# A change to a kernel

A Trainium2 kernel in raw Bass for eight cores. Each change is traced through the code before it is run; then its result is given, and at the end why.

## The inputs

From the reference program:

~~~python
kernel_name = 'mk_audio_tower_d1_tok_audfeat512_r4_d1e34b'
~~~

The reference program's inputs, by name, type and shape, before any split over the cores:

~~~text
x: float32 [32, 256, 23]
L0_tok_W: float32 [128, 115]
L0_tok_b: float32 [128]
L0_tok_gamma: float32 [128]
L0_tok_beta: float32 [128]
L0_attn_W_dq: float32 [128, 64]
L0_attn_W_uq: float32 [64, 128]
L0_attn_W_qr: float32 [64, 16]
L0_attn_W_dkv: float32 [128, 85]
L0_attn_W_ukv: float32 [85, 256]
L0_attn_W_kr: float32 [128, 16]
L0_attn_W_o: float32 [128, 128]
L0_attn_q_ln_g: float32 [64]
L0_attn_q_ln_b: float32 [64]
L0_attn_kv_ln_g: float32 [85]
L0_attn_kv_ln_b: float32 [85]
L0_ffn_gw1: float32 [128, 64]
L0_ffn_gb1: float32 [64]
L0_ffn_gw2: float32 [64, 8]
L0_ffn_gb2: float32 [8]
L0_ffn_we1: float32 [8, 128, 256]
L0_ffn_be1: float32 [8, 256]
L0_ffn_we2: float32 [8, 256, 128]
L0_ffn_be2: float32 [8, 128]
~~~

## The kernel

This version passes the check below. Parts that the changes do not touch are left out, as marked.

~~~python
from contextlib import ExitStack
import numpy as np
import concourse.bass as bass
from concourse import mybir
F32 = mybir.dt.float32
F32R = mybir.dt.float32r
BF16 = mybir.dt.bfloat16
ALU = mybir.AluOpType
ACT = mybir.ActivationFunctionType
AX = mybir.AxisListType
CORES = 8
B_ALL, T_IN, D_IN = 32, 256, 23
B = B_ALL // CORES
CTX = 5
T = T_IN - (CTX - 1)
TILE = T // 2
K_IN = CTX * D_IN
K_PAD = 120
D = 128
N_TOK = B * T
CH = 2 * T
N_CH = N_TOK // CH
CONV_CH = B_ALL * T // CH
CT = CH // TILE
HEADS, DH, R = 8, 16, 2
DQ = DH + R
Q_PROJ, KV_PROJ = D // 2, 2 * D // 3
ROT = HEADS * R
EXPERTS, HID = 8, 256
EPS = 1e-5
SCALE = float(1.0 / np.sqrt(np.float32(DQ)))
STACK = 3 * DQ
SLOT = 64
PROJ_W = 3 * D + 4 * ROT
STAT_W = D + Q_PROJ + KV_PROJ + 1
FRAME_PARTS = (1, 1, 2, 3, 3, 3, 3)
RING = 3
FOLD = 10
W_PIECES = 8
UNITS = N_CH * EXPERTS
ACTS = 8
WIDE = 256
GROUPS = ((0, 1), (1, B))
WARM = (8, 5, 8, 3, 8, 11, 6, 8, 8, 4)
BUSY = {"slots": 1, "stack": 0, "maxima": 2, "masked": 0, "values": 1, "row": 3}
PREPARED = 10
PACK = (("wdq", D, Q_PROJ), ("wdkv", D, KV_PROJ + 1), ("wkr", D, 2 * ROT), ("wo_t", D, D), ("eye", 128, 128),
        ("centre", D, D), ("wq_raw", Q_PROJ, D + 2 * ROT), ("wk_raw", KV_PROJ, 2 * D), ("q_gb", Q_PROJ, 2),
        ("kv_gb", KV_PROJ, 2))
FFN_PACK = (("be1", D, 2 * EXPERTS), ("be2", D, EXPERTS), ("gw1", D, 64), ("gb1", 64, 1), ("gw2", 65, EXPERTS))
TOKEN_PACK = (("trig", TILE, 2 * 4 * ROT), ("rank", TILE, EXPERTS))
R_EXP, R_DIFF, R_END = 2, 13, 24
def width(pack):
    return sum(cols for _, _, cols in pack)
# ... lines 55 to 63 left out
def build(nc, A, out):
    ctx = ExitStack()
    with ctx:
        def sb(name, shape, dt=F32, where=ctx):
            return where.enter_context(nc.sbuf_tensor(name, shape, dt))
        def sem(name):
            return ctx.enter_context(nc.semaphore(name))
# ... lines 71 to 155 left out
        W, F, K = columns(pack, PACK), columns(ffn_pack, FFN_PACK), columns(token_pack, TOKEN_PACK)
# ... lines 157 to 163 left out
        ps = ctx.enter_context(nc.psum_tensor("ps", [128, 8, 512], F32))
        def bank(k, rows, cols, at=0):
            return ps[0:rows, k, at:at + cols]
        def spread_bank(n):
            return BC + (n % 2 if n > EXPERTS else 0)
        TR = 0
        Y = (0, 4, 0, 0)
        S, P, M0, M1 = 2, 4, 6, 7
        G = (0, 1)
        BC, UP = 0, 2
        def score_bank(b, k):
            return TR if (b, k) == (B - 1, 1) else S
        def score_t_bank(b, k):
            return {(B - 2, 1): TR, (B - 1, 0): S, (B - 1, 2): S}.get((b, k), P)
        DOWN = (6, 7)
        OUT = ((M0, 0), (M0, 0), (M1, 256), (M1, 256))
# ... lines 180 to 195 left out
        def relu_out(c):
            return relu_own[:, c * CH:c * CH + CH] if c < N_CH else relu_other[c % RING][:, :]
        def group_tiles(g):
            return slice(2 * GROUPS[g][0], 2 * GROUPS[g][1])
        def group(x, g):
            return x[:, GROUPS[g][0] * T:GROUPS[g][1] * T]
        def chunk(x, c):
            return x[:, c * CH:c * CH + CH]
# ... lines 204 to 233 left out
        def _(pool):
# ... lines 235 to 267 left out
                step(pool.tensor_scalar(wq_g[:, :], wq_raw, q_gb[:, 0:1], None, ALU.mult))
                step(pool.tensor_scalar(wk_g[:, :], wk_raw, kv_gb[:, 0:1], None, ALU.mult))
                assert done == PREPARED
            prepare()
            def split_weights(k):
                if k == 0:
                    pool.wait_ge(s_raw1, 16)
                n = EXPERTS * HID // W_PIECES
                cols = slice(k * n, k * n + n)
                pool.tensor_copy(w1_hi[:, cols], w1_raw[:, cols]).then_inc(s_wsplit, 1)
                pool.wait_ge(s_wsplit, 2 * k + 1)
                pool.tensor_tensor(w1_lo[:, cols], w1_raw[:, cols], w1_hi[:, cols].bitcast(F32), ALU.subtract)\
                    .then_inc(s_wsplit, 1)
            def rotate(b):
                q = b % 2
                pool.wait_ge(s_scaled, 2 * b + 2)
                ra = rope[q][:, :, :, :, :].rearrange("p t s a r -> p (t s a r)")
                pool.tensor_tensor(ra, ra, trig, ALU.mult).then_inc(s_pool, 1)
                pool.wait_ge(s_pool, b + 1)
                rr = rope[q][:, :, :, :, :].rearrange("p t s a (h r) -> p (t s) a h r", r=R)
                pool.tensor_tensor(x_tok[q][:, :, :, :, DH:].rearrange("p t s h r -> p (t s) h r"),
                                   rr[:, :, 0], rr[:, :, 1], ALU.add).then_inc(s_rope, 1)
            def causal(b, parts):
                p = b % 2
                for k in parts:
                    units, t = ((2, p1[p][:, :, :, :]), (4, p0[p][:, 0:2, :, 0:TILE]), (6, p0[p][:, 2:4, :, 0:TILE]))[k]
                    wait(pool, s_masked, 3 * b + k)
                    pool.wait_ge(s_exp, 6 * b + units)
                    pool.tensor_tensor(held[:, 0:1], held[:, 1:2], held[:, 1:2], ALU.mult)
                    v = t.rearrange("p a b q -> p (a b) q")
                    pool.affine_select(out=v, in_=v, compare_op=ALU.is_ge, fill=0.0, base=0,
                                       pattern=[[0, v.shape[1]], [1, TILE]], channel_multiplier=-1)\
                        .then_inc(s_masked, 1)
            def gate_power(c):
                pool.wait_ge(s_var2, c + 1)
                pool.tensor_tensor(st2[:, 1, :], st2[:, 3, :], half4[:, :], ALU.pow).then_inc(s_pow, 1)
            for k in range(2):
                split_weights(k)
            pool.wait_ge(s_bn, CONV_CH + 2)
            pool.tensor_scalar(group(h, 1), group(relu_own, 1), vecs[:, 8:9], vecs[:, 9:10], ALU.mult, ALU.add)\
                .then_inc(s_normed1, 1)
            pool.wait_ge(s_normed1, 1)
            pool.wait_ge(s_hs_hi, 2)
            pool.tensor_tensor(group(hs_lo, 1), group(h, 1), group(hs_hi, 1).bitcast(F32), ALU.subtract)\
                .then_inc(s_hs_lo1, 1)
            split_weights(2)
            pool.wait_ge(s_token, 16)
            rotate(0)
            for k in range(3, 6):
                split_weights(k)
            rotate(1)
            for k in range(6, W_PIECES):
                split_weights(k)
            pool.wait_ge(s_ffn_in, 16)
            pool.tensor_copy(gw1_hi[:, :], gw1).then_inc(s_gsplit, 1)
            pool.wait_ge(s_gsplit, 1)
            pool.tensor_tensor(gw1_lo[:, :], gw1, gw1_hi[:, :].bitcast(F32), ALU.subtract).then_inc(s_gsplit, 1)
            pool.memset(be2_two[:, 2 * EXPERTS:], 0.0)
            pool.tensor_copy(be2_two[:, 0:2 * EXPERTS].rearrange("p (a e) -> p a e", a=2),
                             be2.rearrange("p (a e) -> p a e", a=1).to_broadcast([D, 2, EXPERTS])).then_inc(s_be2, 1)
            for i in range(1, B):
                if i + 1 < B:
                    rotate(i + 1)
                if i >= 2:
                    causal(i - 2, (2,))
                causal(i - 1, (0, 1))
            causal(B - 2, (2,))
            causal(B - 1, (0, 1))
            gate_power(0)
            causal(B - 1, (2,))
            gate_power(1)
        @block.scalar
        def _(act):
            act.dma_start(conv_in[:, :], A["conv_in"]).then_inc(s_conv_in, 16)
            act.dma_start(pack[:, :], A["pack"]).then_inc(s_pack, 16)
            act.wait_ge(s_cell, 2)
            act.activation(warm[:, 0:1], cell[0:TILE, 1:2], ACT.Sqrt)
            act.wait_ge(s_conv_in, 16)
            for c in range(CONV_CH):
                act.wait_ge(s_conv, c + 1)
                if c >= N_CH + RING:
                    act.wait_ge(s_bn, c - RING + 1)
                act.activation(relu_out(c), bank(c % 4, D, CH), ACT.Relu, bias=conv_bias).then_inc(s_relu, 1)
                if c == 4:
                    act.wait_ge(s_pack, 16)
                    act.wait_ge(s_pool_c, 1)
                    act.activation(bq_wide[:, :], ones[0:Q_PROJ, :], ACT.Identity, scale=q_gb[:, 1:2])\
                        .then_inc(s_wide, 1)
                    act.activation(bkv_wide[:, :], ones[0:KV_PROJ, :], ACT.Identity, scale=kv_gb[:, 1:2])\
                        .then_inc(s_wide, 1)
            act.wait_ge(s_fold, 2)
            act.activation(stat_hi[:, :], bank(4, D, STAT_W), ACT.Identity).then_inc(s_fold_hi, 1)
            act.wait_ge(s_fold, 3)
            act.activation(proj_hi[:, :], bank(5, D, PROJ_W), ACT.Identity).then_inc(s_fold_hi, 1)
            act.wait_ge(s_bn, CONV_CH + 1)
            act.activation(vecs[:, 10:11], vecs[:, 3:4], ACT.Sqrt).then_inc(s_root, 1)
            act.wait_ge(s_bn, CONV_CH + 2)
            for g in range(len(GROUPS)):
                act.activation(group(hs_hi, g), group(relu_own, g), ACT.Identity, scale=vecs[:, 8:9],
                               bias=vecs[:, 9:10]).then_inc(s_hs_hi, 1)
            def square(g):
                act.wait_ge(s_stat, g + 1)
                tiles = group_tiles(g)
                act.activation(squares[:, tiles, :], ps[0:TILE, tiles, 0:STAT_W], ACT.Square).then_inc(s_square, 1)
            def token_root(g):
                act.wait_ge(s_varis, g + 1)
                tiles = group_tiles(g)
                act.activation(sums[:, :, tiles], varis[:, :, tiles], ACT.Sqrt).then_inc(s_root, 1)
            def slots_high(b):
                x, sl = x_tok[b % 2], slots[b % 2]
                act.wait_ge(s_rope, b + 1)
                act.wait_ge(s_x, 4 * (b + 1))
                wait(act, s_tr, 4 * (b - 1))
                if b == 0:
                    act.wait_ge(s_pool_c, 3 + 4 + B)
                act.activation(sl[:, :, :, :, 0:DQ].rearrange("p t s h d -> p (t s h) d"),
                               x[:, :, :, :, :].rearrange("p t s h d -> p (t s h) d"), ACT.Identity)\
                    .then_inc(s_slot_hi, 1)
                for side in range(2):
                    at = DQ * (1 + side)
                    act.activation(sl[:, :, side, :, at:at + DQ], x[:, :, side, :, :], ACT.Identity)\
                        .then_inc(s_slot_hi, 1)
            def move_stack(b, k):
                act.wait_ge(s_tr, 4 * b + 2 * k + 1)
                wait(act, s_st, 6 * (b - 2))
                act.activation(stack[b % 3][:, 1 - k, :, 0:TILE],
                               bank(TR, 2 * SLOT, 4 * TILE).rearrange("p (a b) -> p a b", a=4), ACT.Identity)\
                    .then_inc(s_tr_act, 1)
            def max_out(b):
                act.wait_ge(s_mt, b + 1)
                wait(act, s_m_dma[b % 2], 32 * (b // 2))
                act.activation(neg_max_t[b % 2][:, :], bank(S, HEADS, T), ACT.Identity).then_inc(s_mt_out, 1)
            def exp(b, u):
                half, k = u % 2, u // 2
                act.wait_ge(s_st, 6 * b + u + 1)
                if u == 0:
                    wait(act, s_pv, b - 1)
                dst = p1[b % 2][:, :, half, :] if k == 0 else p0[b % 2][:, 2 * k - 2:2 * k, half, :]
                src = bank(score_t_bank(b, k) + half, TILE, 4 * TILE if k == 0 else 2 * WIDE)\
                    .rearrange("p (a b) -> p a b", a=4 if k == 0 else 2)[:, :, 0:TILE if k == 0 else T]
                act.activation(dst, src, ACT.Exp, scale=SCALE).then_inc(s_exp, 1)
            def values_out(b):
                act.wait_ge(s_pv, b + 1)
                wait(act, s_ot, b)
                act.activation(o_sb[:, :, :], bank(M0, D, 2 * T).rearrange("p (a b) -> p a b", a=2), ACT.Identity)\
                    .then_inc(s_o_out, 1)
            def feat_out(b):
                act.wait_ge(s_nt, b + 1)
                wait(act, s_wo, b)
                act.activation(o_feat[:, :], bank(M1, D, T), ACT.Identity).then_inc(s_nt_out, 1)
            def gate_square(c):
                act.wait_ge(s_cen, c + 1)
                act.activation(sq2[:, :, :], bank(G[c], TILE, 4 * D).rearrange("p (a b) -> p a b", a=4), ACT.Square,
                               scale=float(D ** -0.5)).then_inc(s_sq2, 1)
            def gate_high(c):
                act.wait_ge(s_xt, c + 1)
                act.activation(chunk(xh, c), bank(G[c], D, CH), ACT.Identity).then_inc(s_xh, 1)
            def gate_relu(c):
                act.wait_ge(s_gate, c + 1)
                wait(act, s_logit, c)
                act.activation(gh[0:64, :], bank(G[c], 64, CH), ACT.Relu, bias=gb1).then_inc(s_gh, 1)
            def router_exp(c):
                act.wait_ge(s_router, R_END * c + R_EXP)
                act.activation(rt[0][:, :, :], rt[1][:, :, :], ACT.Exp).then_inc(s_rexp, 1)
            def router_tanh(c):
                act.wait_ge(s_router, R_END * c + R_DIFF)
                act.activation(rs[:, 4, :], rs[:, 3, :], ACT.Tanh, scale=0.5).then_inc(s_rexp, 1)
            def combine_out(c):
                act.wait_ge(s_ct, c + 1)
                act.activation(comb_t[c][:, :], bank(G[c], D, CH), ACT.Identity).then_inc(s_ct_out, 1)
            square(0)
            token_root(0)
            slots_high(0)
            square(1)
            move_stack(0, 0)
            move_stack(0, 1)
            token_root(1)
            act.activation(warm[:, 1:2], cell[0:TILE, 0:1], ACT.Exp)
            act.wait_ge(s_pick, 16)
            act.wait_ge(s_blank, 1)
            for i in range(B - 1):
                slots_high(i + 1)
                if i >= 2:
                    values_out(i - 2)
                if i == 0:
                    act.activation(pick[0:2 * EXPERTS, :, :], pick_raw[:, :, :], ACT.Identity).then_inc(s_picked, 1)
                move_stack(i + 1, 0)
                if i >= 1:
                    exp(i - 1, 0)
                    exp(i - 1, 1)
                move_stack(i + 1, 1)
                if i >= 1:
                    exp(i - 1, 2)
                if i >= 2:
                    feat_out(i - 2)
                if i >= 1:
                    exp(i - 1, 3)
                max_out(i)
                if i >= 1:
                    exp(i - 1, 4)
                    exp(i - 1, 5)
            z = B - 1
            values_out(z - 2)
            exp(z - 1, 0)
            exp(z - 1, 1)
            exp(z - 1, 2)
            exp(z - 1, 3)
            max_out(z)
            exp(z - 1, 4)
            exp(z - 1, 5)
            feat_out(z - 2)
            exp(z, 0)
            exp(z, 1)
            exp(z, 2)
            exp(z, 3)
            gate_square(0)
            exp(z, 4)
            exp(z, 5)
            gate_high(0)
            values_out(z - 1)
            gate_relu(0)
            feat_out(z - 1)
            router_exp(0)
            act.activation(warm[:, 0:1], cell[0:TILE, 0:1], ACT.Gelu)
            def gelu(n):
                e, p = n % EXPERTS, n % ACTS
                wait(act, s_down, n - ACTS + 1)
                for half in range(2):
                    act.wait_ge(s_up, 2 * n + half + 1)
                    act.activation(act_f[p][:, half, :], bank(UP + 2 * (n % 2) + half, D, CH), ACT.Gelu,
                                   bias=be1[:, 2 * e + half:2 * e + half + 1]).then_inc(s_gelu, 1)
            gelu(0)
            router_tanh(0)
            gelu(1)
            values_out(z)
            gelu(2)
            combine_out(0)
            gelu(3)
            feat_out(z)
            gelu(4)
            gelu(5)
            gate_square(1)
            gelu(6)
            gate_high(1)
            gelu(7)
            gate_relu(1)
            router_exp(1)
            for n in range(8, UNITS):
                gelu(n)
                if n == 9:
                    router_tanh(1)
                if n == 11:
                    combine_out(1)
        @block.vector
        def _(dve):
            V = nc.vector
            count = {}
            def link(ins, s=s_prep):
                count[s] = count.get(s, 0) + 1
                ins.then_inc(s, 1)
                dve.wait_ge(s, count[s])
            def newton(v, r, w, s):
                link(V.tensor_tensor(w, r, r, ALU.mult), s)
                link(V.scalar_tensor_tensor(w, w, -0.5, v, op0=ALU.mult, op1=ALU.mult), s)
                link(V.scalar_tensor_tensor(r, w, 1.5, r, op0=ALU.add, op1=ALU.mult), s)
            V.memset(idle[:, :], 0.0).then_inc(s_idle, 1)
            dve.wait_ge(s_cell, 1)
            blank = cell[:, 0:1].rearrange("p (a b) -> p a b", a=1)
            V.tensor_copy(pick[:, :, :], blank.to_broadcast([D, EXPERTS, D])).then_inc(s_blank, 1)
            V.tensor_copy(cat[:, :, 2 * EXPERTS:], blank[0:TILE].to_broadcast([TILE, CT, D - 2 * EXPERTS]))\
                .then_inc(s_blank, 1)
            dve.wait_ge(s_cell, 1)
            for x in stack_mem:
                V.tensor_copy(x[:, 8 * T:], cell[:, 0:1].to_broadcast([128, WIDE - T])).then_inc(s_blank, 1)
            dve.wait_ge(s_pack, 16)
            V.tensor_reduce(vecs[:, 11:12], wdq, AX.X, ALU.add).then_inc(s_rowsum, 1)
            V.tensor_reduce(vecs[:, 13:14], wdkv[:, 0:KV_PROJ], AX.X, ALU.add).then_inc(s_rowsum, 1)
            for c in range(CONV_CH):
                dve.wait_ge(s_relu, c + 1)
                V.bn_stats(bn[:, c, :], relu_out(c)).then_inc(s_bn, 1)
                if c == FOLD + 1:
                    dve.wait_ge(s_fold, 1)
                    V.tensor_copy(yq_t[:, :], bank(6, Q_PROJ, D)).then_inc(s_fold_lo, 1)
                    V.tensor_copy(yk_t[:, :], bank(6, KV_PROJ, D, D)).then_inc(s_fold_lo, 1)
                if c == FOLD + 2:
                    V.tensor_copy(eye_r[:, :], eye[0:TILE, 0:TILE]).then_inc(s_fold_lo, 1)
            dve.wait_ge(s_bn, CONV_CH)
            link(V.bn_aggr(bn_mv[:, :], bn[:, :, :].rearrange("p a b -> p (a b)")))
            mean, var = bn_mv[:, 0:1], bn_mv[:, 1:2]
            v, r, w, gr, neg = (vecs[:, k:k + 1] for k in (3, 4, 5, 6, 7))
            V.tensor_scalar(v, var, EPS, None, ALU.add).then_inc(s_bn, 1)
            V.tensor_scalar(neg, mean, -1.0, None, ALU.mult).then_inc(s_prep, 1)
            count[s_prep] += 1
            dve.wait_ge(s_fold_hi, 1)
            V.tensor_tensor(stat_lo[:, :], bank(4, D, STAT_W), stat_hi[:, :].bitcast(F32), ALU.subtract)\
                .then_inc(s_fold_lo, 1)
            dve.wait_ge(s_root, 1)
            link(V.reciprocal(r, vecs[:, 10:11]))
            V.tensor_tensor(gr, r, gamma, ALU.mult).then_inc(s_prep, 1)
            count[s_prep] += 1
            link(V.tensor_tensor(w, r, r, ALU.mult))
            link(V.scalar_tensor_tensor(w, w, -0.5, v, op0=ALU.mult, op1=ALU.mult))
            link(V.scalar_tensor_tensor(vecs[:, 8:9], w, 1.5, gr, op0=ALU.add, op1=ALU.mult))
            V.scalar_tensor_tensor(vecs[:, 9:10], vecs[:, 8:9], neg, beta, op0=ALU.mult, op1=ALU.add).then_inc(s_bn, 1)
            dve.wait_ge(s_bn, CONV_CH + 2)
            def token_sums(g):
# ... lines 574 to 632 left out
            def neg_maximum(b, u):
                half, k = u % 2, u // 2
                dve.wait_ge(s_score, 6 * b + u + 1)
                if u == 0:
                    wait(dve, s_mt, b - 1)
                dst = neg_max[b % 2][:, 0, half, :] if k == 0 else neg_max[b % 2][:, 1, half, 2 * k - 2:2 * k]
                src = bank(score_bank(b, k) + half, TILE, 4 * TILE if k == 0 else 2 * WIDE)\
                    .rearrange("p (a b) -> p a b", a=4 if k == 0 else 2)[:, :, 0:TILE if k == 0 else T]
                V.tensor_reduce(dst, src, AX.X, ALU.max, negate=True).then_inc(s_max, 1)
            def normalise(b):
                dve.wait_ge(s_ot, b + 1)
                wait(dve, s_nt, b)
                o = bank(M1, TILE, 512).rearrange("p (a c) -> p a c", c=32)
                V.reciprocal(o_rec[:, :, :], o[:, :, DH:DH + 1]).then_inc(s_rec, 1)
                dve.wait_ge(s_rec, b + 1)
                V.tensor_tensor(o_tok[:, :, :].rearrange("p t (a d) -> p (t a) d", d=DH), o[:, :, 0:DH],
                                o_rec[:, :, :].to_broadcast([TILE, 16, DH]), ALU.mult).then_inc(s_o_norm, 1)
            def residual(b):
                dve.wait_ge(s_wo, b + 1)
                hb = h[:, b * T:(b + 1) * T]
                V.scalar_tensor_tensor(hb, bank(OUT[b][0], D, T, OUT[b][1]), o_bias[:, :], hb, op0=ALU.add, op1=ALU.add)\
                    .then_inc(s_resid, 1)
            def gate_var(c):
                dve.wait_ge(s_sq2, c + 1)
                V.tensor_reduce(st2[:, 0, :], sq2[:, :, :], AX.X, ALU.add).then_inc(s_chain2, 1)
                dve.wait_ge(s_chain2, 4 * c + 1)
                V.tensor_scalar(st2[:, 3, :], st2[:, 0, :], EPS, None, ALU.add).then_inc(s_var2, 1)
            def gate_rstd(c):
                r, w, v = (st2[:, k, :] for k in (1, 2, 3))
                dve.wait_ge(s_pow, c + 1)
                V.tensor_tensor(w, r, r, ALU.mult).then_inc(s_chain2, 1)
                dve.wait_ge(s_chain2, 4 * c + 2)
                V.scalar_tensor_tensor(w, w, -0.5, v, op0=ALU.mult, op1=ALU.mult).then_inc(s_chain2, 1)
                dve.wait_ge(s_chain2, 4 * c + 3)
                V.scalar_tensor_tensor(r, w, 1.5, r, op0=ALU.add, op1=ALU.mult).then_inc(s_chain2, 1)
            def gate_norm(c):
                dve.wait_ge(s_chain2, 4 * c + 4)
                wait(dve, s_xt, c)
                V.tensor_tensor(xn[:, :, :], bank(G[c], TILE, 4 * D).rearrange("p (a b) -> p a b", a=4),
                                st2[:, 1, :].rearrange("p (a b) -> p a b", b=1).to_broadcast([TILE, CT, D]),
                                ALU.mult).then_inc(s_xn, 1)
            def gate_low(c):
                dve.wait_ge(s_xh, c + 1)
                V.tensor_tensor(chunk(xl, c), bank(G[c], D, CH), chunk(xh, c).bitcast(F32), ALU.subtract)\
                    .then_inc(s_xl, 1)
            def router(c, ops):
                shape = [TILE, CT, EXPERTS]
                logits = bank(G[c], TILE, CT * EXPERTS).rearrange("p (t e) -> p t e", e=EXPERTS)
                t = [x[:, :, :] for x in rt]
                r = [rs[:, k, :] for k in range(6)]
                ranks = rank.rearrange("p (a e) -> p a e", a=1).to_broadcast(shape)
                def over(v):
                    return v.rearrange("p (t a) -> p t a", a=1).to_broadcast(shape)
                def first_largest(k, v, top, sel, tmp):
                    if k == 1:
                        return V.tensor_tensor(sel, v, over(top), ALU.is_equal)
                    if k == 2:
                        return V.tensor_tensor(sel, sel, ranks, ALU.mult)
                    if k == 3:
                        return V.tensor_reduce(tmp, sel, AX.X, ALU.max)
                    return V.tensor_tensor(sel, sel, over(tmp), ALU.is_equal)
                for k in ops:
                    if k == 0:
                        dve.wait_ge(s_logit, c + 1)
                        op = V.tensor_reduce(r[0], logits, AX.X, ALU.max)
                    else:
                        dve.wait_ge(s_router, R_END * c + k)
                    if k == 1:
                        op = V.tensor_tensor(t[1], logits, over(r[0]), ALU.subtract)
                    elif k == R_EXP:
                        dve.wait_ge(s_rexp, 2 * c + 1)
                        op = V.tensor_reduce(r[0], t[0], AX.X, ALU.max)
                    elif k == 3:
                        op = V.tensor_reduce(r[2], t[0], AX.X, ALU.add)
                    elif 4 <= k < 8:
                        op = first_largest(k - 3, t[0], r[0], t[3], r[1])
                    elif k == 8:
                        op = V.scalar_tensor_tensor(t[4], t[3], -2.0, t[0], op0=ALU.mult, op1=ALU.add)
                    elif k == 9:
                        op = V.reciprocal(r[5], r[2])
                    elif k == 10:
                        op = V.tensor_reduce(r[2], t[4], AX.X, ALU.max)
                    elif k == 11:
                        op = V.tensor_tensor(r[3], r[2], r[0], ALU.subtract)
                    elif k == R_DIFF - 1:
                        op = V.tensor_tensor(r[3], r[3], r[5], ALU.mult)
                    elif R_DIFF <= k < R_DIFF + 4:
                        op = first_largest(k - R_DIFF + 1, t[4], r[2], t[5], r[1])
                    elif k == 17:
                        dve.wait_ge(s_rexp, 2 * c + 2)
                        op = V.tensor_scalar(r[1], r[4], -0.5, 0.5, ALU.mult, ALU.add)
                    elif k == 18:
                        op = V.tensor_scalar(r[2], r[4], 0.5, 0.5, ALU.mult, ALU.add)
                    elif k == 19:
                        op = V.tensor_tensor(t[0], t[3], over(r[1]), ALU.mult)
                    elif k == 20:
                        op = V.tensor_tensor(t[1], t[5], over(r[2]), ALU.mult)
                    elif k == 21:
                        op = V.tensor_tensor(t[2], t[0], t[1], ALU.add)
                    elif k == 22:
                        wait(dve, s_ct, c)
                        op = V.tensor_copy(cat[:, :, 0:EXPERTS], t[2])
                    elif k == 23:
                        op = V.tensor_tensor(cat[:, :, EXPERTS:2 * EXPERTS], t[2], cat[:, :, 0:EXPERTS].bitcast(F32), ALU.subtract)
                    op.then_inc(s_router, 1)
            V.tensor_scalar(group(h, 0), group(relu_own, 0), vecs[:, 8:9], vecs[:, 9:10], ALU.mult, ALU.add)\
                .then_inc(s_normed, 1)
            dve.wait_ge(s_normed, 1)
            dve.wait_ge(s_hs_hi, 1)
            V.tensor_tensor(group(hs_lo, 0), group(h, 0), group(hs_hi, 0).bitcast(F32), ALU.subtract)\
                .then_inc(s_hs_lo, 1)
            dve.wait_ge(s_fold_hi, 2)
            dve.wait_ge(s_fold, 4)
            V.tensor_tensor(proj_lo[:, :], bank(5, D, PROJ_W), proj_hi[:, :].bitcast(F32), ALU.subtract)\
                .then_inc(s_fold_lo, 1)
            V.tensor_copy(bias_row[:, :], bank(7, TILE, 2 * D + 2 * ROT)).then_inc(s_fold_lo, 1)
            V.tensor_copy(v_bias[:, :], bank(7, D, 1, 300)).then_inc(s_fold_lo, 1)
            token_sums(0)
            token_var(0)
            token_rstd(0)
            scale(0)
            slots_low(0)
            token_sums(1)
            move_stack(0, 0)
            token_var(1)
            move_stack(0, 1)
            token_rstd(1)
            for i in range(B - 1):
                scale(i + 1)
                neg_maximum(i, 0)
                neg_maximum(i, 1)
                slots_low(i + 1)
                neg_maximum(i, 2)
                neg_maximum(i, 3)
                move_stack(i + 1, 0)
                if i >= 2:
                    normalise(i - 2)
                neg_maximum(i, 4)
                move_stack(i + 1, 1)
                neg_maximum(i, 5)
                if i >= 2:
                    residual(i - 2)
                if i == 0:
                    dve.wait_ge(s_fold, 5)
                    V.tensor_copy(be2_hi[:, :], bank(M0, D, D, 304)).then_inc(s_be2, 1)
                    dve.wait_ge(s_be2, 2)
                    V.tensor_tensor(be2_lo[:, :], bank(M0, D, D, 304), be2_hi[:, :].bitcast(F32), ALU.subtract)\
                        .then_inc(s_be2, 1)
                    V.tensor_copy(o_bias[:, :], bank(M0, D, 1, 300)).then_inc(s_fold_lo, 1)
                    dve.wait_ge(s_fold_lo, 8)
            z = B - 1
            for u in range(6):
                neg_maximum(z, u)
            normalise(B - 3)
            residual(B - 3)
            gate_var(0)
            gate_rstd(0)
            gate_norm(0)
            gate_low(0)
            normalise(B - 2)
            router(0, range(R_EXP))
            def weigh(n):
                p = n % ACTS
                dve.wait_ge(s_gelu, 2 * n + 2)
                dve.wait_ge(s_bc, n + 1)
                share = bank(spread_bank(n), D, CH).rearrange("p (a b) -> p a b", a=1).to_broadcast([D, 2, CH])
                V.tensor_tensor(act_f[p][:, :, :], act_f[p][:, :, :], share, ALU.mult).then_inc(s_weighed, 1)
            def finish(c):
                halves = 1 + c // (N_CH - 1)
                dve.wait_ge(s_resid, B)
                dve.wait_ge(s_down, EXPERTS * (c + 1))
                for k in range(halves):
                    cols = slice(k * CH // halves, (k + 1) * CH // halves)
                    V.tensor_tensor(total[c][:, cols], bank(DOWN[c], D, CH)[:, cols], chunk(h, c)[:, cols], ALU.add)\
                        .then_inc(s_total, 1)
            router(0, range(R_EXP, R_DIFF))
            residual(B - 2)
            router(0, range(R_DIFF, R_END))
            normalise(z)
            weigh(0)
            residual(z)
            weigh(1)
            gate_var(1)
            gate_rstd(1)
            gate_norm(1)
            weigh(2)
            gate_low(1)
            weigh(3)
            router(1, range(R_EXP))
            weigh(4)
            router(1, range(R_EXP, R_DIFF))
            weigh(5)
            router(1, range(R_DIFF, R_END))
            for n in range(6, UNITS):
                weigh(n)
                if n == EXPERTS + 2:
                    finish(0)
            finish(1)
        @block.tensor
        def _(pe):
            mm = nc.tensor.matmul
            def three(dst, w_hi, w_lo, x_hi, x_lo, first=True, last=True):
                mm(dst, w_hi, x_hi, start=first, stop=False)
                mm(dst, w_hi, x_lo, start=False, stop=False)
                return mm(dst, w_lo, x_hi, start=False, stop=last)
            def fold():
                mm(bank(4, D, D), centre, eye, start=True, stop=True)
                mm(bank(4, D, Q_PROJ, D), centre, wdq, start=True, stop=True)
                mm(bank(4, D, KV_PROJ + 1, D + Q_PROJ), centre, wdkv, start=True, stop=True)\
                    .then_inc(s_fold, 1)
                pe.wait_ge(s_fold_lo, 2)
                mm(bank(5, D, D), yq_t[:, :], wq_g[:, 0:D], start=True, stop=True)
                mm(bank(5, D, 2 * D, D), yk_t[:, :], wk_g[:, :], start=True, stop=True)
                mm(bank(5, D, 2 * ROT, 3 * D), yq_t[:, :], wq_g[:, D:], start=True, stop=True)
                mm(bank(5, D, 2 * ROT, 3 * D + 2 * ROT), centre, wkr, start=True, stop=True)\
                    .then_inc(s_fold, 1)
                pe.wait_ge(s_wide, 2)
                mm(bank(7, TILE, D), bq_wide[:, :], wq_raw[:, 0:D], start=True, stop=True)
                mm(bank(7, TILE, D, D), bkv_wide[:, :], wk_raw[:, 0:D], start=True, stop=True)
                mm(bank(7, TILE, 2 * ROT, 2 * D), bq_wide[:, :], wq_raw[:, D:], start=True, stop=True)
                mm(bank(7, D, 1, 300), wk_raw[:, D:], kv_gb[:, 1:2], start=True, stop=True).then_inc(s_fold, 1)
            def keep_warm(n, k):
                for _ in range(n):
                    mm(bank(k, 128, 512), idle[:, 0:128], idle[:, :], start=True, stop=True)
            pe.wait_ge(s_idle, 1)
            keep_warm(WARM[6], M1)
            pe.wait_ge(s_conv_in, 16)
            first_of = {sum(FRAME_PARTS[:k]): s for k, s in enumerate(s_frames)}
            for c in range(CONV_CH):
                if c in first_of:
                    pe.wait_ge(first_of[c], 16)
                wait(pe, s_relu, c - 3)
                mm(bank(c % 4, D, CH), conv_w, chunk(frames, c), start=True, stop=True).then_inc(s_conv, 1)
                if c == FOLD:
                    pe.wait_ge(s_prepared, PREPARED)
                    mm(bank(6, Q_PROJ, D), wdq, centre, start=True, stop=True)
                    mm(bank(6, KV_PROJ, D, D), wdkv[:, 0:KV_PROJ], centre, start=True, stop=True).then_inc(s_fold, 1)
            fold()
            keep_warm(WARM[5], M0)
            def stat(g):
                pe.wait_ge((s_hs_lo, s_hs_lo1)[g], 1)
                pe.wait_ge(s_fold_lo, 4 if g == 0 else 7)
                tiles = group_tiles(g)
                for j in range(tiles.start, tiles.stop):
                    t = slice(j * TILE, (j + 1) * TILE)
                    last = three(bank(j, TILE, STAT_W), hs_hi[:, t], hs_lo[:, t], stat_hi[:, :], stat_lo[:, :])
# ... lines 879 to 890 left out
            def to_stack(b, k):
                if b >= 1:
                    pe.wait_ge(s_tr_act, 2 * b + k)
                    keep_warm(BUSY["slots"], TR)
                pe.wait_ge(s_slot_hi, 3 * b + 3)
                pe.wait_ge(s_slot_lo, 2 * b + 2)
# ... lines 897 to 903 left out
            def wide(b, half, side, m):
                at = (4 * side + m) * T
                return stack_mem[b % 3][SLOT * half:SLOT * half + SLOT, at:at + WIDE]
            def score(b, k):
                st, at = stack[b % 3], score_bank(b, k)
                if k == 0:
                    wait(pe, s_mt_out, b)
                    if b >= 1:
                        keep_warm(BUSY["stack"], S)
                    else:
                        pe.wait_ge(s_blank, 5)
                    pe.wait_ge(s_tr_act, 2 * b + 2)
                    pe.wait_ge(s_tr_dve, 2 * b + 2)
                if at == S:
                    wait(pe, s_max, 6 * b + (2 if b == B - 1 and k else 2 * k))
                if k == 0:
                    dst = [bank(at + half, TILE, 4 * TILE).rearrange("p (a b) -> p a b", a=4) for half in range(2)]
                    for j in range(4):
                        for half in range(2):
                            rows = slice(SLOT * half, SLOT * half + SLOT)
                            mm(dst[half][:, j], st[rows, 0, j, 0:TILE], st[rows, 1, j, 0:TILE],
                               start=j == 0, stop=False, skip_group_check=True)
                    for half in range(2):
                        mm(dst[half], eye_bf, mask, start=False, stop=True, skip_group_check=True).then_inc(s_score, 1)
                else:
                    dst = [bank(at + half, TILE, 2 * WIDE).rearrange("p (a b) -> p a b", a=2) for half in range(2)]
                    for j in range(2):
                        m = 2 * k - 2 + j
                        for half in range(2):
                            mm(dst[half][:, j], st[SLOT * half:SLOT * half + SLOT, 0, m, TILE:], wide(b, half, 1, m),
                               start=j == 0, stop=False, skip_group_check=True)
                    for half in range(2):
                        mm(dst[half][:, :, TILE:T], eye_bf, mask[:, 0:2, :], start=False, stop=True,
                           skip_group_check=True).then_inc(s_score, 1)
            def score_t(b, k, warm_up=0):
                st, at = stack[b % 3], score_t_bank(b, k)
                if k == 0:
                    pe.wait_ge(s_v, 2)
                if at == TR:
                    pe.wait_ge(s_max, 6 * B - 2)
                elif (b, k) == (B - 1, 0):
                    pe.wait_ge(s_mt_out, B)
                else:
                    wait(pe, s_exp, {(B - 2, 2): 6 * b + 2, (B - 1, 1): 6 * b, (B - 1, 2): 6 * b + 2}
                         .get((b, k), 6 * b + 2 * k))
                keep_warm(warm_up, at)
                if k == 0:
                    pe.wait_ge(s_m_dma[b % 2], 32 * (b // 2 + 1))
                for j in range(4 if k == 0 else 2):
                    m = j if k == 0 else 2 * k - 2 + j
                    for half in range(2):
                        rows = slice(SLOT * half, SLOT * half + SLOT)
                        if k == 0:
                            last = mm(bank(at + half, TILE, TILE, j * TILE), st[rows, 1, j, TILE:], st[rows, 0, j, TILE:],
                                      start=True, stop=True)
                        else:
                            last = mm(bank(at + half, TILE, WIDE, j * WIDE), st[rows, 1, m, 0:TILE], wide(b, half, 0, m),
                                      start=True, stop=True)
                        if j == (3 if k == 0 else 1):
                            last.then_inc(s_st, 1)
            def max_t(b):
                pe.wait_ge(s_max, 6 * b + 6)
                for t in range(2):
                    last = nc.tensor.transpose(bank(S, HEADS, TILE, t * TILE),
                                               neg_max[b % 2][:, t, :, :].rearrange("p a b -> p (a b)"),
                                               eye[0:TILE, 0:TILE])
                last.then_inc(s_mt, 1)
            def values(b):
                q = b % 2
                wait(pe, s_o_out if b and OUT[b - 1][0] == M1 else s_resid, b)
                if b == 0:
                    pe.wait_ge(s_fold_lo, 8)
                keep_warm(BUSY["masked"], M0)
                pe.wait_ge(s_masked, 3 * b + 3)
                pe.wait_ge(s_v, b + 1)
                o = bank(M0, D, 2 * T).rearrange("p (g t) -> p g t", g=2)
                for g in range(2):
                    for j in range(4):
                        mm(o[32 * j:32 * j + 32, g], v_ones[b][:, 0, 4 * g + j, :], p0[q][:, j, g, :],
                           start=g == 0, stop=False, skip_group_check=True)
                    for j in range(4):
                        last = mm(o[32 * j:32 * j + 32, g, TILE:], v_ones[b][:, 1, 4 * g + j, :],
                                  p1[q][:, j, g, :], start=False, stop=True, skip_group_check=True)
                last.then_inc(s_pv, 1)
            def values_t(b):
                wait(pe, s_resid if b and OUT[b - 1][0] == M1 else s_nt_out, b)
                keep_warm(BUSY["values"], M1)
                pe.wait_ge(s_o_out, b + 1)
                for t in range(2):
                    for g in range(2):
                        last = nc.tensor.transpose(bank(M1, TILE, D, (2 * t + g) * D),
                                                   o_sb[:, g, t * TILE:t * TILE + TILE], eye)
                last.then_inc(s_ot, 1)
            def normed_t(b):
                pe.wait_ge(s_o_norm, b + 1)
                for t in range(2):
                    last = nc.tensor.transpose(bank(M1, D, TILE, t * TILE), o_tok[:, t, :], eye[0:TILE, 0:TILE])
                last.then_inc(s_nt, 1)
            def output(b):
                pe.wait_ge(s_nt_out, b + 1)
                mm(bank(OUT[b][0], D, T, OUT[b][1]), wo_t, o_feat[:, :], start=True, stop=True).then_inc(s_wo, 1)
            def gate_centre(c):
                pe.wait_ge(s_resid, 2 * c + 2)
                if c == 0:
                    pe.wait_ge(s_exp, 6 * (B - 2) + 4)
                for j in range(CT):
                    t = slice(c * CH + j * TILE, c * CH + (j + 1) * TILE)
                    last = mm(bank(G[c], TILE, D, j * D), h[:, t], centre, start=True, stop=True)
                last.then_inc(s_cen, 1)
            def gate_t(c):
                pe.wait_ge(s_xn, c + 1)
                for j in range(CT):
                    last = nc.tensor.transpose(bank(G[c], D, TILE, j * TILE), xn[:, j, :], eye[0:TILE, 0:TILE])
                last.then_inc(s_xt, 1)
            def gate(c):
                pe.wait_ge(s_xl, c + 1)
                if c == 0:
                    pe.wait_ge(s_gsplit, 2)
                three(bank(G[c], 64, CH), gw1_hi[:, :], gw1_lo[:, :], chunk(xh, c), chunk(xl, c)).then_inc(s_gate, 1)
            def logits(c):
                pe.wait_ge(s_gh, c + 1)
                for j in range(CT):
                    last = mm(bank(G[c], TILE, EXPERTS, EXPERTS * j), gh[:, j * TILE:j * TILE + TILE], gw2,
                              start=True, stop=True)
                last.then_inc(s_logit, 1)
            def combine_t(c):
                pe.wait_ge(s_router, R_END * (c + 1))
                for j in range(CT):
                    last = mm(bank(G[c], D, TILE, j * TILE), cat[:, j, :], eye_r[:, :], start=True, stop=True)
                last.then_inc(s_ct, 1)
            def up(n):
                c, e = divmod(n, EXPERTS)
                if n < 2:
                    pe.wait_ge(s_exp, 6 * B - 2 * n)
                    pe.wait_ge(s_wsplit, 2 * W_PIECES)
                for half in range(2):
                    wait(pe, s_gelu, 2 * (n - 2) + half + 1)
                    cols = slice(e * HID + half * D, e * HID + half * D + D)
                    three(bank(UP + 2 * (n % 2) + half, D, CH), w1_hi[:, cols], w1_lo[:, cols],
                          chunk(xh, c), chunk(xl, c)).then_inc(s_up, 1)
            def spread(n):
                c, e = divmod(n, EXPERTS)
                pe.wait_ge(s_ct_out, c + 1)
                if n == 0:
                    pe.wait_ge(s_picked, 1)
                wait(pe, s_weighed, n - 1 if n > EXPERTS else n)
                mm(bank(spread_bank(n), D, CH), pick[:, e, :], comb_t[c][:, :], start=True, stop=True).then_inc(s_bc, 1)
            def bias(c):
                pe.wait_ge(s_be2, 3)
                pe.wait_ge(s_ct_out, c + 1)
                pe.wait_ge(*((s_o_out, B), (s_resid, B))[c])
                mm(bank(DOWN[c], D, CH), be2_hi[:, :], comb_t[c][:, :], start=True, stop=False)
                mm(bank(DOWN[c], D, CH), be2_lo[:, :], comb_t[c][:, :], start=False, stop=False)
            def down(n):
                c, e = divmod(n, EXPERTS)
                pe.wait_ge(s_raw2, 16)
                pe.wait_ge(s_weighed, n + 1)
                for half in range(2):
                    cols = slice(e * HID + half * D, e * HID + half * D + D)
                    last = mm(bank(DOWN[c], D, CH), w2[:, cols], act_f[n % ACTS][:, half, :], start=False,
                              stop=e == EXPERTS - 1 and half == 1)
                last.then_inc(s_down, 1)
            pe.wait_ge(s_relu, CONV_CH)
            stat(0)
            project(0)
            keep_warm(WARM[0], M1)
            stat(1)
            pe.wait_ge(s_v, 1)
            keep_warm(WARM[7], TR)
            to_stack(0, 0)
            project(1)
            keep_warm(WARM[1], M1)
            to_stack(0, 1)
            pe.wait_ge(s_masks, 16)
            keep_warm(WARM[2], M1)
            for i in range(B - 1):
                score(i, 0)
                if i >= 2:
                    values(i - 2)
                else:
                    keep_warm(WARM[3 + 5 * i], M1)
                score(i, 1)
                to_stack(i + 1, 0)
                if i >= 1:
                    score_t(i - 1, 0, BUSY["maxima"])
                else:
                    keep_warm(WARM[3], M1)
                if i >= 2:
                    values_t(i - 2)
                score(i, 2)
                to_stack(i + 1, 1)
                if i >= 1:
                    score_t(i - 1, 1)
                if i >= 2:
                    normed_t(i - 2)
                if i + 2 < B:
                    project(i + 2)
                max_t(i)
                if i >= 1:
                    score_t(i - 1, 2)
                if i >= 2:
                    output(i - 2)
                keep_warm(BUSY["row"], M1)
                if i == 0:
                    pe.wait_ge(s_fold_lo, 7)
                    mm(bank(M0, D, 1, 300), wo_t, v_bias[:, :], start=True, stop=True)
                    pe.wait_ge(s_be2, 1)
                    mm(bank(M0, D, D, 304), be2_two[:, :], eye,
                       start=True, stop=True).then_inc(s_fold, 1)
            z = B - 1
            score(z, 0)
            score(z, 1)
            values(z - 2)
            score_t(z - 1, 0, 2)
            score(z, 2)
            values_t(z - 2)
            score_t(z - 1, 1, 2)
            max_t(z)
            score_t(z - 1, 2, 2)
            normed_t(z - 2)
            output(z - 2)
            score_t(z, 0, 6)
            gate_centre(0)
            score_t(z, 1, 2)
            score_t(z, 2, 2)
            gate_t(0)
            values(z - 1)
            gate(0)
            values_t(z - 1)
            logits(0)
            normed_t(z - 1)
            up(0)
            output(z - 1)
            up(1)
            values(z)
            up(2)
            values_t(z)
            combine_t(0)
            up(3)
            normed_t(z)
            spread(0)
            up(4)
            output(z)
            bias(0)
            up(5)
            spread(1)
            gate_centre(1)
            down(0)
            up(6)
            spread(2)
            down(1)
            gate_t(1)
            up(7)
            spread(3)
            gate(1)
            down(2)
            logits(1)
            for n in range(3, UNITS):
                if n + 5 < UNITS:
                    up(n + 5)
                if n == 6:
                    combine_t(1)
                if n + 1 < UNITS:
                    spread(n + 1)
                if n == EXPERTS:
                    bias(1)
                down(n)
def packed(pack, arrays):
    rows = max(r for _, r, _ in pack)
    rows = 128 if rows > TILE else rows
    return np.concatenate([np.pad(arrays[n], ((0, rows - arrays[n].shape[0]), (0, cols - arrays[n].shape[1])))
                           for n, _, cols in pack], 1)
def kernel(**inputs):
    import ml_dtypes
    import concourse.bacc as bacc
    from concourse.bass_utils import run_bass_kernel_spmd as run
    a = {n: np.asarray(v) for n, v in inputs.items()}
    t = {n[len("L0_attn_"):]: v for n, v in a.items() if n.startswith("L0_attn_")}
    f = {n[len("L0_ffn_"):]: v for n, v in a.items() if n.startswith("L0_ffn_")}
    pos = np.arange(T, dtype=np.float64).reshape(2, TILE).T[:, :, None]
    cos, sin = (np.broadcast_to(x, (TILE, 2, ROT)) for x in (np.cos(pos), np.sin(pos)))
    tri = np.where(np.arange(TILE)[None, :] <= np.arange(TILE)[:, None], 0.0, -3.0e38)
    one_of = np.eye(EXPERTS, dtype=np.float32)
    common = {
        "conv_in": np.concatenate([np.pad(a["L0_tok_W"].T, ((0, D - K_IN), (0, 0))),
                                   np.stack([a["L0_tok_b"], a["L0_tok_gamma"], a["L0_tok_beta"]], 1)], 1),
        "pack": packed(PACK, {
            "wdq": t["W_dq"], "wdkv": t["W_dkv"], "wkr": t["W_kr"],
            "wo_t": t["W_o"].T.reshape(4, 2, DH, D).transpose(1, 0, 2, 3).reshape(D, D),
            "eye": np.eye(128, dtype=np.float32), "centre": (np.eye(D) - 1.0 / D).astype(np.float32),
            "wq_raw": np.concatenate([t["W_uq"], t["W_qr"]], 1),
            "wk_raw": np.concatenate([t["W_ukv"][:, :D], t["W_ukv"][:, D:].reshape(KV_PROJ, 4, 2, DH)
                                      .transpose(0, 2, 1, 3).reshape(KV_PROJ, D)], 1),
            "q_gb": np.stack([t["q_ln_g"], t["q_ln_b"]], 1), "kv_gb": np.stack([t["kv_ln_g"], t["kv_ln_b"]], 1)}),
        "ffn_pack": packed(FFN_PACK, {
            "be1": f["be1"].reshape(EXPERTS, 2, D).transpose(2, 0, 1).reshape(D, 2 * EXPERTS), "be2": f["be2"].T,
            "gw1": f["gw1"], "gb1": f["gb1"][:, None], "gw2": np.concatenate([f["gw2"], f["gb2"][None]], 0)}),
        "token_pack": packed(TOKEN_PACK, {
            "trig": np.concatenate([cos, sin, cos, sin], 2).reshape(TILE, 2 * 4 * ROT).astype(np.float32),
            "rank": np.broadcast_to(np.arange(EXPERTS, 0, -1), (TILE, EXPERTS)).astype(np.float32)}),
        "masks": np.stack([np.eye(TILE)] + [tri] * 4, 1).astype(ml_dtypes.bfloat16),
        "pick": np.broadcast_to(np.concatenate([one_of, one_of], 0)[:, :, None], (2 * EXPERTS, EXPERTS, D)),
        "we1": f["we1"].transpose(1, 0, 2).reshape(D, EXPERTS * HID),
        "we2": f["we2"].reshape(EXPERTS, 2, D, D).transpose(2, 0, 1, 3).reshape(D, EXPERTS * HID),
    }
    common = {f"in_{n}_dram": np.ascontiguousarray(v) for n, v in common.items()}
    frames = np.concatenate([a["x"][:, i:i + T].transpose(2, 0, 1) for i in range(CTX)]
                            + [np.zeros((K_PAD - K_IN, B_ALL, T), np.float32)], 0)
    per_core = []
    for core in range(CORES):
# ... lines 1214 to 1216 left out
    aps = {n[3:-5]: nc.dram_tensor(n, v.shape, mybir.dt.from_np(v.dtype), kind="ExternalInput").ap()
           for n, v in per_core[0].items()}
    out = nc.dram_tensor("out_dram", (D, N_TOK), F32, kind="ExternalOutput").ap()
# ... lines 1220 to 1223 left out
~~~

## The check

Each version is built for the chip and then run in the instruction-level simulator with its race detector on. The run must end, and the outputs must be finite and agree with the reference within bounds. A version can fail by a data race, a semaphore race, a deadlock, NaN or inf, wrong values, a read of memory that it has not written, or a refusal by the build. The simulator fills memory that was never written with NaN and refuses most reads of bytes that still belong to an earlier tile.

## Change 1, to the kernel above

~~~diff
--- before.py
+++ after.py
@@ -332,9 +332,8 @@
                     causal(i - 2, (2,))
                 causal(i - 1, (0, 1))
             causal(B - 2, (2,))
-            causal(B - 1, (0, 1))
             gate_power(0)
-            causal(B - 1, (2,))
+            causal(B - 1, (0, 1, 2))
             gate_power(1)
         @block.scalar
         def _(act):
@@ -476,17 +475,18 @@
             exp(z - 1, 4)
             exp(z - 1, 5)
             feat_out(z - 2)
+            values_out(z - 1)
+            gate_square(0)
             exp(z, 0)
             exp(z, 1)
             exp(z, 2)
             exp(z, 3)
-            gate_square(0)
+            feat_out(z - 1)
             exp(z, 4)
             exp(z, 5)
             gate_high(0)
-            values_out(z - 1)
             gate_relu(0)
-            feat_out(z - 1)
+            values_out(z)
             router_exp(0)
             act.activation(warm[:, 0:1], cell[0:TILE, 0:1], ACT.Gelu)
             def gelu(n):
@@ -499,11 +499,10 @@
             gelu(0)
             router_tanh(0)
             gelu(1)
-            values_out(z)
             gelu(2)
+            feat_out(z)
             combine_out(0)
             gelu(3)
-            feat_out(z)
             gelu(4)
             gelu(5)
             gate_square(1)
@@ -783,13 +782,14 @@
             z = B - 1
             for u in range(6):
                 neg_maximum(z, u)
-            normalise(B - 3)
-            residual(B - 3)
+            normalise(z - 2)
+            residual(z - 2)
             gate_var(0)
+            normalise(z - 1)
             gate_rstd(0)
             gate_norm(0)
+            residual(z - 1)
             gate_low(0)
-            normalise(B - 2)
             router(0, range(R_EXP))
             def weigh(n):
                 p = n % ACTS
@@ -806,9 +806,8 @@
                     V.tensor_tensor(total[c][:, cols], bank(DOWN[c], D, CH)[:, cols], chunk(h, c)[:, cols], ALU.add)\
                         .then_inc(s_total, 1)
             router(0, range(R_EXP, R_DIFF))
-            residual(B - 2)
+            normalise(z)
             router(0, range(R_DIFF, R_END))
-            normalise(z)
             weigh(0)
             residual(z)
             weigh(1)
@@ -1114,36 +1113,40 @@
             score(z, 0)
             score(z, 1)
             values(z - 2)
+            score(z, 2)
             score_t(z - 1, 0, 2)
-            score(z, 2)
             values_t(z - 2)
-            score_t(z - 1, 1, 2)
+            score_t(z - 1, 1)
+            keep_warm(2, P)
             max_t(z)
-            score_t(z - 1, 2, 2)
+            score_t(z - 1, 2)
             normed_t(z - 2)
             output(z - 2)
-            score_t(z, 0, 6)
+            keep_warm(3, S)
+            values(z - 1)
             gate_centre(0)
-            score_t(z, 1, 2)
-            score_t(z, 2, 2)
+            score_t(z, 0, 4)
+            values_t(z - 1)
+            score_t(z, 1, 3)
+            score_t(z, 2, 3)
+            normed_t(z - 1)
+            output(z - 1)
+            keep_warm(3, G[1])
             gate_t(0)
-            values(z - 1)
+            keep_warm(4, G[1])
             gate(0)
-            values_t(z - 1)
+            values(z)
             logits(0)
-            normed_t(z - 1)
             up(0)
-            output(z - 1)
             up(1)
-            values(z)
+            values_t(z)
             up(2)
-            values_t(z)
+            normed_t(z)
             combine_t(0)
             up(3)
-            normed_t(z)
             spread(0)
+            output(z)
             up(4)
-            output(z)
             bias(0)
             up(5)
             spread(1)
~~~

### Trace

1. Hunks in order.
 - Pool tail: `gate_power(0)` moves ahead of all three `causal(B - 1, ...)` parts (s_masked, s_pow).
 - Scalar tail: `values_out(2)` and `gate_square(0)` move before `exp(3,0)`, `feat_out(2)` between `exp(3,3)` and `exp(3,4)`, and `values_out(3)` before `router_exp(0)` (s_o_out, s_sq2, s_nt_out; banks 6, 7, 0).
 - Scalar, second part: `feat_out(3)` moves before `combine_out(0)`.
 - Vector: `normalise(2)` now follows `gate_var(0)`, and `residual(2)` precedes `gate_low(0)` (bank 7, s_o_norm, s_resid).
 - Vector, second part: `normalise(3)` moves between router pieces.
 - Tensor tail: reordered. `score(3,2)` precedes `score_t(2,0,2)`. The warm-ups inside `score_t(2,1)` and `score_t(2,2)` go away. Loose `keep_warm(2, P)`, `keep_warm(3, S)`, `keep_warm(3, G[1])` and `keep_warm(4, G[1])` appear (banks 4, 2, 1, 1).

2. Constants: B = 4, z = 3, TR = 0 (banks 0, 1), S = 2 (2, 3), P = 4 (4, 5), M0 = 6, M1 = 7. `score_bank(3,1)` is TR. `score_t_bank` gives (2,0) P, (2,1) TR, (2,2) P, (3,0) S, (3,1) P, (3,2) S.

3. Pool. `causal(2,(2,))` waits s_exp 18. `gate_power(0)` waits s_var2 1, which needs `gate_var(0)`, then `gate_square(0)`, then `gate_centre(0)`. Could that chain need `causal(3)`? `gate_centre(0)` follows `values(2)` on the tensor queue, which needs s_masked 9 from `causal(2,*)`, already issued. No cycle here.

4. Scalar tail. `values_out(2)` waits s_pv 3 from `values(2)`, whose prerequisites include exp(2,*) and s_masked 9. `exp(3,0)` waits s_st 19 from `score_t(3,0)`, after `gate_centre(0)` on the tensor queue. `feat_out(2)` waits s_nt 3 from `normed_t(2)`, issued after `score_t(3,2)`; that one waits s_exp 6*3+2 = 20, met by exp(3,0) and exp(3,1). `normed_t(2)` also needs s_o_norm 3, and `normalise(2)` sits right after `gate_var(0)`. `values_out(3)` needs `values(3)`, issued after `gate(0)`; `gate_high(0)` precedes it on the scalar queue. All advance.

5. Vector. `gate_rstd(0)` waits s_pow 1, free of step 3. `residual(2)` waits s_wo 3 from `output(2)`, which needs `feat_out(2)`. `gate_norm(0)` only feeds `gate_t(0)`, issued after `output(2)`. `normalise(3)` waits s_ot 4 from `values_t(3)`; before that lie `logits(0)`, `up(0)` and `up(1)`, the last needing s_exp 22. `combine_t(0)` comes after `normed_t(3)`, so the second router piece is not needed first. `output(3)` waits s_nt_out 4; `feat_out(3)` now runs after `gelu(2)`, whose `up(2)` is before `normed_t(3)`. No deadlock is found.

6. Tensor, the new `keep_warm(2, P)`. It runs
 `mm(bank(k, 128, 512), idle[:, 0:128], idle[:, :], start=True, stop=True)`
 with k = 4, over all 128 partitions and the whole 2 KiB bank, and has no wait of its own. Who holds bank 4 then? `score_t(2,0,2)` wrote banks 4 and 5, `bank(at + half, TILE, TILE, j * TILE)` with at = 4. Its reader is `exp(2,0)`, whose `src = bank(score_t_bank(b, k) + half, ...)` is bank 4 for half 0, after `act.wait_ge(s_st, 6 * b + u + 1)` = 13.

7. Does anything between force `exp(2,0)` to finish? The waits after `score_t(2,0)` are these.
 - `values_t(1)`: OUT[0] is M0, so `wait(pe, s_nt_out, 1)`, then `s_o_out >= 2`. `values_out(1)` is issued on the scalar queue before `exp(z - 1, 0)`, so neither count covers the exp.
 - `score_t(2,1)`: at is TR, so it takes `pe.wait_ge(s_max, 6 * B - 2)` = 22 and not the s_exp branch. The 22nd increment is `neg_maximum(3,3)`, which reads `score(3,1)`; the vector code up to there has no wait on s_exp in the printed lines and needs no tensor work issued from `score_t(2,0)` on.
 - k = 1 there, so the s_m_dma wait is skipped.
 None reaches s_exp 13.

8. Is a hidden wait possible through the omitted `wait` body? It can only wait on the semaphore passed, and none passed here is s_exp. An increment after s_st 13 by the scalar engine would be needed, and the first one the tensor queue asks for is `score_t(2,2)`'s s_exp 14, issued after the warm-up and `max_t(3)`. In the old code that warm-up came inside `score_t(z - 1, 2, 2)`, behind `wait(pe, s_exp, ...)` with 6*2+2 = 14. The diff lifts it ahead of that wait.

9. Consequence: two zero matmuls write bank 4 while `exp(2,0)` may be pending or reading. The Trainium skill, on PSUM, says that a TensorE write and a ScalarE read of one bank and quadrant at once raise a collision, and that accesses must be guarded by bank. If the write lands first, the exp reads zeros, so p0/p1 would be finite but wrong. Which happens is a matter of timing; the pair has no order either way.

10. `keep_warm(3, S)` on bank 2: `max_t(3)` wrote it and `max_out(3)` reads it. `output(1)` before it waits s_nt_out 2, and `feat_out(1)` is after `max_out(3)` on the scalar queue, which the Trainium skill calls strict FIFO. That one is covered.

11. `keep_warm(3, G[1])` on bank 1: its last reader, `exp(2,3)`, is covered by s_masked 9 in `values(2)`. The four-pass warm-up is likewise covered, since `gate_centre(1)` has not yet used bank 1. `gate_centre(0)` on bank 0 waits s_exp 16, after `exp(2,2)`. `values(3)` on bank 6 waits s_o_out 3 and s_masked 12. `output(2)` writes bank 7 columns 256 on, after `normalise(2)` and `feat_out(2)`. `values_t(3)` waits s_resid 3. These hold.

12. Weighing: the single fault is `keep_warm(2, P)` against `exp(2,0)` on bank 4. It lacks an ordering edge on every schedule, whereas wrong values would need a particular timing. No build rule or deadlock appears to come before it. The forecast is a data race reported on PSUM bank 4 between the tensor write and the scalar read.

Verdict before the run: it fails with a data race (chance of passing: 4 in 100).

### Result

The version failed with a data race.

~~~text
PsumBankConflict: PSUM bank conflict (core 0): Activation READ(ps) and the earlier PE WRITE(ps) both use PSUM bank 4, partitions 0-31, and nothing orders them: the earlier instruction is PE instruction #409 and engine Activation is only synchronized with PE instructions through #397.
Prior Instruction I-1529 :  PE Matmult out=[dt.float32@ps_set+2048:[[4096, 128], [1, 512]]] in=[dt.bfloat16@idle_set:[[512, 128], [1, 512]], dt.bfloat16@idle_set:[[512, 128], [1, 128]]] start_tensor_calc=True stop_tensor_calc=True tile_size=(128, 128) tile_position=(0, 0) 
Current Instruction I-386 : ACT Activation wait:S[s_pv]>=1 out=[dt.float32@p1_0_set:[[1008, 126], [252, 4], [1, 126]]] in=[dt.float32@ps_set+2048:[[4096, 126], [1, 504]], 0, 0.2357022762298584, 0] func=ActivationFunctionType.Exp  update:S[s_exp]++1
~~~

## Trying a fix

Steps 6 and 7 found it: PE #409 is the second pass of `keep_warm(2, P)`, and the Activation read waiting s_pv>=1 is `exp(2,0)` on bank 4. Bank 6 is free there: `values_t(1)` waited s_o_out 2 and `values(1)` s_resid 1.

~~~diff
--- before.py
+++ after.py
@@ -1118,5 +1118,5 @@
             values_t(z - 2)
             score_t(z - 1, 1)
-            keep_warm(2, P)
+            keep_warm(2, M0)
             max_t(z)
             score_t(z - 1, 2)
~~~

No warm-up then touches bank 4 before `score_t(2,2)` has waited for s_exp 14. Bank 6 has no pending reader at that place, and its next content comes from `output(1)`, which starts afresh. No count changes. The other new warm-ups on banks 1 and 2 follow s_exp 16 and s_nt_out 2, and the reordered queues show no cycle. The left-out lines are the remaining risk. Chance of passing: 90 in 100.

The patched version passed the check.

The patched version passed, so the run confirms both the order of the banks and the reordered queues; it was not run on a chip. The patch cures the fault with no added wait and keeps the warm-up's place and its two passes. The forecast's "No warm-up then touches bank 4 before `score_t(2,2)`" is too wide: `score_t(2,0)` runs two of its own there, behind `s_exp` 12 and before its scores.

## Why change 1 failed

The deciding rule is in the Trainium skill's PSUM page: a TensorE write and a ScalarE read of one bank and quadrant need a semaphore guard. Before the change, these lines had one: `score_t(z - 1, 2, 2)` ran the same warm-up behind `wait(pe, s_exp, ...)` with 6·2+2 = 14.

A chip would be exposed too, by a collision or by scores overwritten with zeros before the read (not run).

The trace in hindsight. The forecast before the first run was right. Step 7 decided it by showing that no wait between `score_t(2, 0)` and the warm-up reaches `s_exp` 13; step 8 placed the lost guard at 14. The result settles step 8's doubt about the left-out `wait` body: it adds no such order.

Step 9 is false in "p0/p1 would be finite but wrong": `exp(2, 0)` has k = 0 and writes only `p1`, as the message's `p1_0_set` shows.

Step 10's clearance of `keep_warm(3, S)` holds in the code through `s_nt_out` 2. The patched version leaves that line on bank 2 and passes, which bears the step out. Steps 3 to 5 found no deadlock, and the patched version, with the same order, supports that.

To carry over. When a filler matmul is lifted out of a helper and placed before the helper's wait, list the last reader of its PSUM bank and find a wait already passed on that queue that covers this reader.
